# A change to a kernel

A Trainium2 kernel in raw Bass. Each change is traced through the code before it is run; then its result is given, and at the end why.

## The inputs

From the reference program:

~~~python
kernel_name = 'mk_adaln_d1_jaxref_r8_c98aa2'
~~~

The reference program's inputs, by name, type and shape:

~~~text
L0_attn_x: float32 [2, 2048, 128]
L0_attn_a_param: float32 [128]
L0_attn_w_in: float32 [8, 16, 16]
L0_attn_w_a: float32 [8, 16, 16]
L0_ffn_rw1: float32 [128, 512]
L0_ffn_rb1: float32 [512]
L0_ffn_rw2: float32 [512, 8]
L0_ffn_rb2: float32 [8]
L0_ffn_w1: float32 [8, 128, 512]
L0_ffn_b1: float32 [8, 512]
L0_ffn_w2: float32 [8, 512, 128]
L0_ffn_b2: float32 [8, 128]
L0_c: float32 [2, 128]
L0_wmod: float32 [128, 768]
~~~

## The kernel

This version passes the check below.

~~~python
from contextlib import ExitStack
import concourse.bass as bass
from concourse import mybir
ALU = mybir.AluOpType
ACT = mybir.ActivationFunctionType
AX = mybir.AxisListType
F32 = mybir.dt.float32
BF16 = mybir.dt.bfloat16
I32 = mybir.dt.int32
P = 128
EPS = 1e-5
GATE_FLOOR = 0.25
NEG_HUGE = -3.0e38
EULER = 2.718281828459045
def adaln_block(nc, x, a_param, w_in, w_a, rw1, rb1, rw2, rb2, w1, b1, w2, b2, c, wmod, out):
    B, T, D = x.shape
    NH, HB, _ = w_in.shape
    HID = rw1.shape[1]
    NE = rw2.shape[1]
    TOK = B * T
    NT = TOK // P
    GT = 4
    G = GT * P
    NG = TOK // G
    GPB = NG // B
    HC = HID // P
    TOPK = 2
    HALVES = 2
    SL = HALVES * P
    REG = TOK + SL
    ROW = D + 2
    WE = HID + HC
    U = 4
    TILES = (TOPK * TOK + NE * (SL - 1)) // SL
    KT = TOK // SL
    RG = 2
    RB = RG * GT
    NR = NG // RG
    assert D == P and HC == GT and B == 2 and NG == 8 and TILES >= 3 * U
    x_t = x.rearrange("b (n p) d -> p (b n) d", p=P)
    out_t = out.rearrange("b (n p) d -> p (b n) d", p=P)
    with ExitStack() as ctx:
        def sb(name, shape, dt=F32):
            return ctx.enter_context(nc.sbuf_tensor(name, shape, dt))
        def ps(name, shape, dt=F32):
            return ctx.enter_context(nc.psum_tensor(name, shape, dt))
        def sem(name):
            return ctx.enter_context(nc.semaphore(name))
        sorted_rows = nc.dram_tensor("sorted_rows", [NE * REG + SL, ROW], F32)
        expert_out = nc.dram_tensor("expert_out", [TOPK * TOK, D], F32)
        xs = sb("xs", [P, NT, D])
        wx_bd = sb("wx_bd", [P, P])
        wa_bd = sb("wa_bd", [P, P])
        rw1_s = sb("rw1_s", [P, HID])
        rw2_s = sb("rw2_s", [P, HC, NE])
        rb2_s = sb("rb2_s", [1, NE])
        w1_s = sb("w1_s", [P, NE * WE])
        w2_s = sb("w2_s", [P, NE * HC * D])
        wmod_s = sb("wmod_s", [P, 6 * D])
        NSM = B + 1 + HC + NE * HC
        small = sb("small", [NSM, P])
        smallT = sb("smallT", [P, NSM])
        cT = smallT[:, 0:B]
        apar = smallT[:, B:B + 1]
        rb1_s = smallT[:, B + 1:B + 1 + HC]
        b1_c = smallT[:, B + 1 + HC:NSM].rearrange("p (e h) -> p e h", h=HC)
        wx_c = sb("wx_c", [P, HB])
        wa_c = sb("wa_c", [P, HB])
        csil = sb("csil", [P, 3, B])
        csil_b = sb("csil_b", [P, B, P])
        softp = sb("softp", [P, 8])
        modc = sb("modc", [P, 6, B])
        gac = sb("gac", [P, 3, B])
        sbB = sb("sbB", [P, B, D])
        cbB = sb("cbB", [P, B, D])
        gbB = sb("gbB", [P, B, D])
        gbS = sb("gbS", [P, B, D])
        ident = sb("ident", [P, P])
        before = sb("before", [P, P], BF16)
        ones_bf = sb("ones_bf", [P, P], BF16)
        ones_row = sb("ones_row", [1, P])
        half_neg = sb("half_neg", [P, GT])
        euler = sb("euler", [P, RB])
        b2_in = sb("b2_in", [P, NE * D // P])
        b2_r = sb("b2_r", [P, 2, NE * D // P])
        b2_p = sb("b2_p", [P, 3, NE * D // P], BF16)
        b2_s = sb("b2_s", [3, NE * D], BF16)
        st1 = sb("st1", [P, NT, 6])
        mv1 = sb("mv1", [P, NT, 2])
        ve1 = sb("ve1", [P, NT])
        rs1 = sb("rs1", [P, NT])
        st2 = sb("st2", [P, NT, 6])
        mv2 = sb("mv2", [P, NT, 2])
        ve2 = sb("ve2", [P, NT])
        rs2 = sb("rs2", [P, NT])
        xn = sb("xn", [P, 2, GT, D])
        hT = sb("hT", [P, TOK])
        tx = sb("tx", [P, TOK])
        ta = sb("ta", [P, 2, G])
        av = sb("av", [P, TOK])
        qv = sb("qv", [P, TOK])
        yv = hT
        rows = sb("rows", [P, NT, TOPK, ROW])
        h2T = sb("h2T", [P, 2, G])
        hr = [z[:, 0:HC * G].rearrange("p (h t) -> p h t", h=HC) for z in (av, qv)]
        iota_i = sb("iota_i", [P, 256], I32)
        eid = sb("eid", [P, RB, NE])
        eid8 = sb("eid8", [P, RB, NE])
        ereg = sb("ereg", [P, RB, NE])
        lg = sb("lg", [P, RB, NE])
        t1 = sb("t1", [P, RB, NE])
        t2 = sb("t2", [P, RB, NE])
        mk = sb("mk", [P, TOPK, RB, NE])
        best = sb("best", [P, TOPK, RB])
        bidx = sb("bidx", [P, TOPK, RB])
        mboth = sb("mboth", [P, NT, NE], BF16)
        mcum = sb("mcum", [P, NR + 1, NE])
        mcum_b = sb("mcum_b", [P, NR + 1, NE], BF16)
        msum = sb("msum", [P, NE])
        dlt = sb("dlt", [P, 2, RB])
        edl = sb("edl", [P, 2, RB])
        prb = sb("prb", [P, 2, RB])
        slots = sb("slots", [P, RB, NE])
        slotf = sb("slotf", [P, TOPK, NT])
        sloti = sb("sloti", [P, TOPK, NT], I32)
        padr = sb("padr", [P, HALVES, ROW])
        cf = sb("cf", [1, NE])
        kslots = sb("kslots", [1, KT])
        tauf = sb("tauf", [1, TILES])
        cmpk = sb("cmpk", [1, NE, KT])
        te = sb("te", [1, NE])
        sinc = sb("sinc", [1, NE])
        one8 = sb("one8", [1, NE])
        cmpt = sb("cmpt", [1, TILES, NE])
        cmpu = sb("cmpu", [1, TILES, NE])
        tf = sb("tf", [1, 5, TILES])
        tab_row = sb("tab_row", [1, TILES], I32)
        tab_e = sb("tab_e", [1, TILES], I32)
        pad_f = sb("pad_f", [1, NE])
        pad_i = sb("pad_i", [1, NE], I32)
        spare = [0]
        def in_tx(n):
            spare[0] += n
            assert spare[0] <= TOK
            return tx[:, spare[0] - n:spare[0]]
        xr = in_tx(U * HALVES * ROW).rearrange("p (u n r) -> p u n r", u=U, n=HALVES)
        hsT = in_tx(2 * HC * SL).rearrange("p (r h t) -> p r h t", r=2, h=HC)
        yo = in_tx(2 * HALVES * D).rearrange("p (r n d) -> p r n d", r=2, n=HALVES)
        xT = h2T[:, :, 0:SL]
        w1_t = sb("w1_t", [P, 2, WE])
        y01 = av[:, 0:2 * TOPK * G].rearrange("p (r k n d) -> p r k n d", r=2, k=TOPK, d=D)
        fo = qv[:, 0:4 * G].rearrange("p (r k n d) -> p r k n d", r=2, k=2, d=D)
        bank = [ps(f"bank{i}", [P, 512]) for i in range(8)]
        def sems(*names):
            return [sem(n) for n in names]
        s_x = sems(*(f"s_x{g}" for g in range(NG)))
        s_small, s_wmod, s_wc, s_rw, s_w1, s_w2, s_b2in, s_b2s = sems(
            "s_small", "s_wmod", "s_wc", "s_rw", "s_w1", "s_w2", "s_b2in", "s_b2s")
        s_zero, s_ident, s_const, s_wsel, s_wbd, s_turned, s_cols, s_absa, s_ecs, s_esp, s_cs = sems(
            "s_zero", "s_ident", "s_const", "s_wsel", "s_wbd", "s_turned", "s_cols", "s_absa", "s_ecs",
            "s_esp", "s_cs")
        s_modc, s_modb, s_modok, s_softp, s_modrow, s_b2p, s_dve = sems(
            "s_modc", "s_modb", "s_modok", "s_softp", "s_modrow", "s_b2p", "s_dve")
        s_var1, s_rstd1, s_xn, s_xnT, s_hT, s_z, s_ta, s_exp, s_u, s_m, s_y, s_yT = sems(
            "s_var1", "s_rstd1", "s_xn", "s_xnT", "s_hT", "s_z", "s_ta", "s_exp", "s_u", "s_m", "s_y", "s_yT")
        s_res, s_var2, s_rstd2, s_h2, s_h2t, s_h2T, s_dup, s_rl1, s_hr, s_lg, s_lgc, s_mask, s_pos = sems(
            "s_res", "s_var2", "s_rstd2", "s_h2", "s_h2t", "s_h2T", "s_dup", "s_rl1", "s_hr", "s_lg", "s_lgc",
            "s_mask", "s_pos")
        s_dlt, s_edl, s_slot, s_disp, s_cnt, s_tab, s_pad = sems(
            "s_dlt", "s_edl", "s_slot", "s_disp", "s_cnt", "s_tab", "s_pad")
        s_xr = sems(*(f"s_xr{i}" for i in range(U)))
        s_txp, s_xT, s_w1t, s_l1, s_hs, s_l2, s_yo, s_fin = sems(
            "s_txp", "s_xT", "s_w1t", "s_l1", "s_hs", "s_l2", "s_yo", "s_fin")
        s_sc = sems(*(f"s_sc{i}" for i in range(U)))
        s_y01 = sems("s_y01a", "s_y01b")
        s_out = sems("s_outa", "s_outb")
        rows_i = rows[:, :, :, :].bitcast(I32)
        padr_i = padr[:, :, :].bitcast(I32)
        xr_i = xr.bitcast(I32)
        block = ctx.enter_context(nc.Block())
        def cols(g):
            return slice(g * G, (g + 1) * G)
        def tiles(g):
            return slice(g * GT, (g + 1) * GT)
        def blk(r):
            return slice(r * RB, (r + 1) * RB)
        PLAN = [stage.split(":") for stage in """
            ln1s:0 ln1s:1 setup:0 ln1n:0 ln1n:1 mod:0 ln1s:2 mod:1 gate:0 ln1n:2 ln1s:3 mod:2 gate:1 ln1n:3 mod:3
            gate:2 gate:3 late:0 mult:0 mult:1 mult:2 mult:3
            scan:0 scan:1 ln2s:0 scan:2 ln2s:1 scan:3 ln2s:2 ln2n:0 rout:0 ln2s:3 ln2n:1 ln1s:4 ln1s:5 logi:0
            rout:1 ln2n:2 ln1n:4 ln1s:6 ln1n:5 logi:1 ln2n:3 ln1s:7 top:0 mod:4 mod:5 pos:0 disp:0 disp:1
            gate:4 ln1n:6 mod:6 gate:5 ln1n:7 mod:7 gate:6 gate:7 mult:4 mult:5 mult:6 mult:7
            rout:2 scan:4 scan:5 logi:2 ln2s:4 scan:6 rout:3 ln2s:5 scan:7 logi:3 ln2s:6 ln2n:4 top:1 ln2s:7
            ln2n:5 rout:4 pos:1 disp:2 logi:4 rout:5 disp:3 ln2n:6 logi:5 ln2n:7 top:2 rout:6 pos:2 disp:4
            disp:5 logi:6 rout:7 logi:7 top:3 pos:3 disp:6 disp:7""".split()]
        PLAN = [(name, int(n)) for name, n in PLAN]
        def run(stages):
            for name, n in PLAN:
                if name in stages:
                    stages[name](n)
        TURNS = [(name, g) for name, g in PLAN if name in ("ln1n", "scan", "ln2n")]
        READ = {"ln1n": s_hT, "scan": s_res, "ln2n": s_h2T}
        READER = {"ln1n": "ln1n", "scan": "ln2s", "ln2n": "ln2n"}
        for (name, g), later in zip(TURNS, TURNS[2:]):
            assert PLAN.index((READER[name], g)) < PLAN.index(later), (name, g, later)
        def turn_bank(name, g):
            return bank[TURNS.index((name, g)) % 2]
        def wait_turn_bank(pe, name, g):
            n = TURNS.index((name, g))
            if n >= 2:
                before_name, before_g = TURNS[n - 2]
                pe.wait_ge(READ[before_name], before_g + 1)
        LOOPS = (TILES - 3) // U
        def expert_steps(eng, body, last):
            for s in range(U):
                body(s, s)
            with eng.Fori(1, LOOPS) as n:
                for u in range(U):
                    body(n * U + u, u)
            for s in range(LOOPS * U, last):
                body(s, s % U)
        def static(s):
            return isinstance(s, int)
        def rounds(s, u):
            return (s - u) // U + 1
        @block.sync
        def _(sp):
            sp.dma_start(xs[:, tiles(0), :], x_t[:, tiles(0), :]).then_inc(s_x[0], 16)
            sp.dma_start(wmod_s[:, :], wmod).then_inc(s_wmod, 16)
            for g in range(1, GPB):
                sp.dma_start(xs[:, tiles(g), :], x_t[:, tiles(g), :]).then_inc(s_x[g], 16)
            sp.dma_start(rw1_s[:, :], rw1).then_inc(s_rw, 16)
            sp.dma_start(rw2_s[:, :, :], rw2.rearrange("(c p) e -> p c e", p=P)).then_inc(s_rw, 16)
            sp.dma_start(rb2_s[:, :], rb2.rearrange("(a e) -> a e", a=1)).then_inc(s_rw, 16)
            sp.dma_start(b2_in[:, :], b2.rearrange("e (q n) -> (e q) n", q=P // NE)).then_inc(s_b2in, 16)
            for g in range(GPB, NG):
                sp.dma_start(xs[:, tiles(g), :], x_t[:, tiles(g), :]).then_inc(s_x[g], 16)
            for e in range(NE):
                sp.dma_start(w1_s[:, e * WE:e * WE + HID], w1[e]).then_inc(s_w1, 16)
                sp.dma_start(w2_s[:, e * HC * D:(e + 1) * HC * D].rearrange("p (c d) -> p c d", c=HC),
                             w2[e].rearrange("(c p) d -> p c d", p=P)).then_inc(s_w2, 16)
            sp.wait_ge(s_b2p, 1)
            for k in range(3):
                sp.dma_start(b2_s[k:k + 1, :], b2_p[:, k, :]).then_inc(s_b2s, 16)
            def padding(row):
                sp.dma_start(sorted_rows[row, :].rearrange("(n p) r -> p n r", p=P),
                             padr[:, :, :]).then_inc(s_pad, 16)
            sp.wait_ge(s_const, 8)
            padding(slice(NE * REG, NE * REG + SL))
            sp.wait_ge(s_tab, 1)
            for e in range(NE):
                padding(bass.ds(sp.value_load(pad_i[0:1, e:e + 1], min_val=e * REG, max_val=e * REG + TOK), SL))
            sp.wait_ge(s_pad, 16 * (NE + 1))
            sp.wait_ge(s_disp, 16 * TOPK * NT)
            def load(s, u):
                r = sp.value_load(tab_row[0:1, bass.ds(s, 1)], min_val=0, max_val=NE * REG)
                if not (static(s) and s < U):
                    sp.wait_ge(s_sc[u], 16 * HALVES * (rounds(s, u) - 1))
                sp.dma_start(xr[:, u, :, :], sorted_rows[bass.ds(r, SL), :]
                             .rearrange("(n p) r -> p n r", p=P)).then_inc(s_xr[u], 16)
            expert_steps(sp, load, TILES)
            for u in range(U):
                sp.wait_ge(s_sc[u], 16 * HALVES * ((TILES - 1 - u) // U + 1))
            for g in range(NG):
                if g >= 2:
                    sp.wait_ge(s_fin, g - 1)
                for k in range(TOPK):
                    sp.dma_start(y01[:, g % 2, k, :, :],
                                 expert_out[k * TOK + g * G:k * TOK + (g + 1) * G, :]
                                 .rearrange("(n p) d -> p n d", p=P)).then_inc(s_y01[g % 2], 16)
        @block.gpsimd
        def _(pool):
            p = nc.gpsimd
            p.memset(ident[:, :], 0.0).then_inc(s_zero, 1)
            p.memset(half_neg[:, :], -0.5).then_inc(s_const, 1)
            pool.wait_ge(s_zero, 1)
            p.affine_select(out=ident[:, :], in_=ident[:, :], compare_op=ALU.not_equal, fill=1.0,
                            base=0, pattern=[[-1, P]], channel_multiplier=1).then_inc(s_ident, 1)
            pool.wait_ge(s_wc, 32)
            for w_c, w_bd in ((wx_c, wx_bd), (wa_c, wa_bd)):
                blocks = w_bd[:, :].rearrange("p (h e) -> p h e", h=NH)
                ins = p.affine_select(out=blocks, in_=w_c[:, :].unsqueeze(1).to_broadcast([P, NH, HB]),
                                      compare_op=ALU.is_ge, fill=0.0, base=0, pattern=[[-HB, NH], [0, HB]],
                                      channel_multiplier=1)
            ins.then_inc(s_wsel, 1)
            pool.wait_ge(s_wsel, 1)
            for w_bd in (wx_bd, wa_bd):
                blocks = w_bd[:, :].rearrange("p (h e) -> p h e", h=NH)
                ins = p.affine_select(out=blocks, in_=blocks, compare_op=ALU.is_ge, fill=0.0, base=HB - 1,
                                      pattern=[[HB, NH], [0, HB]], channel_multiplier=-1)
            ins.then_inc(s_wbd, 1)
            def rstd1(g):
                pool.wait_ge(s_var1, g + 1)
                p.tensor_tensor(rs1[:, tiles(g)], ve1[:, tiles(g)], half_neg[:, :], ALU.pow).then_inc(s_rstd1, 1)
            def constants(_):
                p.memset(before[:, :], 1.0).then_inc(s_zero, 1)
                pool.wait_ge(s_zero, 2)
                p.affine_select(out=before[:, :], in_=before[:, :], compare_op=ALU.is_gt, fill=0.0,
                                base=0, pattern=[[1, P]], channel_multiplier=-1).then_inc(s_const, 1)
                p.memset(ones_bf[:, :], 1.0).then_inc(s_const, 1)
                p.memset(ones_row[:, :], 1.0).then_inc(s_const, 1)
                p.memset(euler[:, :], EULER).then_inc(s_const, 1)
                p.iota(iota_i[:, 0:RB * NE], pattern=[[0, RB], [1, NE]], base=0, channel_multiplier=0)
                p.iota(iota_i[0:1, 64:64 + KT], pattern=[[SL, KT]], base=0, channel_multiplier=0)
                p.iota(iota_i[0:1, 128:128 + TILES], pattern=[[1, TILES]], base=0,
                       channel_multiplier=0).then_inc(s_const, 1)
                for k in range(TOPK):
                    ins = p.iota(rows_i[:, :, k, D + 1], pattern=[[P, NT]], base=k * TOK, channel_multiplier=1)
                ins.then_inc(s_const, 1)
                p.memset(padr[:, :, :], 0.0).then_inc(s_zero, 1)
                pool.wait_ge(s_zero, 3)
                p.iota(padr_i[:, :, D + 1], pattern=[[P, HALVES]], base=TOPK * TOK,
                       channel_multiplier=1).then_inc(s_const, 1)
            def rstd2(g):
                pool.wait_ge(s_var2, g + 1)
                p.tensor_tensor(rs2[:, tiles(g)], ve2[:, tiles(g)], half_neg[:, :], ALU.pow).then_inc(s_rstd2, 1)
            def exp_delta(r):
                pool.wait_ge(s_dlt, r + 1)
                p.tensor_tensor(edl[:, r % 2, :], euler[:, :], dlt[:, r % 2, :], ALU.pow).then_inc(s_edl, 1)
            def dispatch(g):
                pool.wait_ge(s_slot, g // RG + 1)
                pool.wait_ge(s_dup, g + 1)
                for t in range(g * GT, (g + 1) * GT):
                    for k in range(TOPK):
                        p.indirect_dma_start(
                            sorted_rows[:, :], bass.IndirectOffsetOnAxis(ap=sloti[:, k, t:t + 1], axis=0),
                            rows[:, t, k, :], None).then_inc(s_disp, 16)
            run({"ln1s": rstd1, "late": constants, "ln2s": rstd2, "top": exp_delta, "disp": dispatch})
            last_row = pool.to_reg(TOPK * TOK - 1)
            for s in range(TILES):
                for n in range(HALVES):
                    pool.wait_ge(s_yo, HALVES * s + n + 1)
                    p.indirect_dma_start(
                        expert_out[:, :], bass.IndirectOffsetOnAxis(ap=xr_i[:, s % U, n, D + 1:D + 2], axis=0),
                        yo[:, s % 2, n, :], None, bounds_check=last_row, oob_is_err=False).then_inc(s_sc[s % U], 16)
        @block.scalar
        def _(act):
            act.dma_start(small[0:B, :], c).then_inc(s_small, 16)
            act.dma_start(small[B:B + 1, :], a_param.rearrange("(a p) -> a p", a=1)).then_inc(s_small, 16)
            act.dma_start(small[B + 1:B + 1 + HC, :], rb1.rearrange("(h p) -> h p", p=P)).then_inc(s_small, 16)
            act.dma_start(small[B + 1 + HC:NSM, :], b1.rearrange("e (h p) -> (e h) p", p=P)).then_inc(s_small, 16)
            act.dma_start(wx_c[:, :], w_in.rearrange("h d e -> (h d) e")).then_inc(s_wc, 16)
            act.dma_start(wa_c[:, :], w_a.rearrange("h d e -> (h d) e")).then_inc(s_wc, 16)
            act.wait_ge(s_cols, 1)
            nc.scalar.activation(csil[:, 0, :], cT, ACT.Exp, scale=-1.0).then_inc(s_ecs, 1)
            act.wait_ge(s_absa, 1)
            nc.scalar.activation(softp[:, 1:2], softp[:, 0:1], ACT.Exp, scale=-1.0).then_inc(s_esp, 1)
            def modulate(g):
                act.wait_ge(s_xnT, g + 1)
                if g == 0:
                    act.wait_ge(s_modok, 1)
                b = g // GPB
                nc.scalar.activation(hT[:, cols(g)], turn_bank("ln1n", g)[:, :], ACT.Identity,
                                     bias=modc[:, 0, b:b + 1], scale=gac[:, 0, b:b + 1]).then_inc(s_hT, 1)
            def gates(g):
                act.wait_ge(s_z, g + 1)
                nc.scalar.activation(tx[:, cols(g)], bank[2][:, :], ACT.Tanh, scale=0.5)
                nc.scalar.activation(ta[:, g % 2, :], bank[3][:, :], ACT.Tanh, scale=0.5).then_inc(s_ta, 1)
            def decay(g):
                if g == 0:
                    act.wait_ge(s_softp, 1)
                act.wait_ge(s_ta, g + 1)
                nc.scalar.activation(av[:, cols(g)], ta[:, g % 2, :], ACT.Exp, bias=softp[:, 6:7],
                                     scale=softp[:, 6:7])
                nc.scalar.activation(qv[:, cols(g)], ta[:, g % 2, :], ACT.Exp, bias=softp[:, 7:8],
                                     scale=softp[:, 7:8]).then_inc(s_exp, 1)
            def multiplier(g):
                act.wait_ge(s_u, g + 1)
                nc.scalar.activation(qv[:, cols(g)], qv[:, cols(g)], ACT.Sqrt, bias=gac[:, 2, 0:1],
                                     scale=-0.25).then_inc(s_m, 1)
            def router_copy(g):
                act.wait_ge(s_h2t, g + 1)
                if g >= 2:
                    act.wait_ge(s_rl1, HC * (g - 1))
                nc.scalar.copy(h2T[:, g % 2, :], turn_bank("ln2n", g)[:, :]).then_inc(s_h2T, 1)
                nc.scalar.copy(rows[:, tiles(g), 1, 0:D], rows[:, tiles(g), 0, 0:D]).then_inc(s_dup, 1)
            def router_silu(g):
                if g >= 2:
                    act.wait_ge(s_lg, g - 1)
                for h in range(HC):
                    act.wait_ge(s_rl1, HC * g + h + 1)
                    nc.scalar.activation(hr[g % 2][:, h, :], bank[4 + h % 2][:, :], ACT.Silu,
                                         bias=rb1_s[:, h:h + 1]).then_inc(s_hr, 1)
            def gates_and_decay(g):
                gates(g)
                decay(g)
            run({"ln1n": modulate, "gate": gates_and_decay, "mult": multiplier, "ln2n": router_copy,
                 "rout": router_silu})
            def hidden(s, u):
                for q in range(2):
                    act.wait_ge(s_l1, 2 * s + q + 1)
                    if q == 0 and not (static(s) and s < 2):
                        act.wait_ge(s_l2, 2 * (s - 1))
                    for h in (2 * q, 2 * q + 1):
                        ins = nc.scalar.activation(
                            hsT[:, u % 2, h, :], bank[2 + 2 * (u % 2) + q][:, (h % 2) * SL:(h % 2 + 1) * SL],
                            ACT.Silu, bias=w1_t[:, u % 2, HID + h:HID + h + 1])
                    ins.then_inc(s_hs, 1)
            expert_steps(act, hidden, TILES)
            for g in range(NG):
                act.wait_ge(s_fin, g + 1)
                act.dma_start(out_t[:, tiles(g), :], fo[:, g % 2, 1, :, :]).then_inc(s_out[g % 2], 16)
            for i in range(2):
                act.wait_ge(s_out[i], 16 * (NG // 2))
        @block.vector
        def _(dve):
            chain = [0]
            def link(ins):
                chain[0] += 1
                ins.then_inc(s_dve, 1)
                dve.wait_ge(s_dve, chain[0])
            v = nc.vector
            def stats(st, mv, ve, g, done):
                for t in range(g * GT, (g + 1) * GT):
                    ins = v.bn_stats(st[:, t, :], xs[:, t, :])
                link(ins)
                for t in range(g * GT, (g + 1) * GT):
                    ins = v.bn_aggr(mv[:, t, :], st[:, t, :])
                link(ins)
                v.tensor_scalar(ve[:, tiles(g)], mv[:, tiles(g), 1], EPS, None, ALU.add).then_inc(done, 1)
            def ln1_stats(g):
                dve.wait_ge(s_x[g], 16)
                stats(st1, mv1, ve1, g, s_var1)
            def ln1_norm(g):
                dve.wait_ge(s_rstd1, g + 1)
                if g >= 2:
                    dve.wait_ge(s_xnT, g - 1)
                for j in range(GT):
                    t = g * GT + j
                    ins = v.tensor_scalar(xn[:, g % 2, j, :], xs[:, t, :], mv1[:, t, 0:1], rs1[:, t:t + 1],
                                          ALU.subtract, ALU.mult)
                ins.then_inc(s_xn, 1)
            def setup(_):
                dve.wait_ge(s_turned, 1)
                v.tensor_copy(smallT[:, :], bank[7][:, 0:NSM]).then_inc(s_cols, 1)
                dve.wait_ge(s_cols, 1)
                v.scalar_tensor_tensor(softp[:, 0:1], apar, -1.0, apar, ALU.mult, ALU.max).then_inc(s_absa, 1)
                dve.wait_ge(s_ecs, 1)
                link(v.tensor_scalar(csil[:, 1, :], csil[:, 0, :], 1.0, None, ALU.add))
                link(v.reciprocal(csil[:, 2, :], csil[:, 1, :]))
                link(v.tensor_tensor(csil[:, 0, :], cT, csil[:, 2, :], ALU.mult))
                v.tensor_copy(csil_b[:, :, :], csil[:, 0, :].unsqueeze(2).to_broadcast([P, B, P])).then_inc(s_cs, 1)
                dve.wait_ge(s_modc, 1)
                link(v.tensor_copy(modc[:, :, :], bank[6][:, 0:6 * B].rearrange("p (i b) -> p i b", b=B)))
                v.memset(gac[:, 2, :], 0.25)
                v.tensor_scalar(gac[:, 0, :], modc[:, 1, :], 1.0, None, ALU.add).then_inc(s_modok, 1)
            def softplus():
                dve.wait_ge(s_esp, 1)
                link(v.tensor_scalar(softp[:, 2:3], softp[:, 1:2], 2.0, None, ALU.add))
                link(v.reciprocal(softp[:, 3:4], softp[:, 2:3]))
                link(v.tensor_tensor(softp[:, 2:3], softp[:, 1:2], softp[:, 3:4], ALU.mult))
                link(v.tensor_tensor(softp[:, 3:4], softp[:, 2:3], softp[:, 2:3], ALU.mult))
                link(v.tensor_scalar(softp[:, 4:5], softp[:, 3:4], 1 / 17, 1 / 15, ALU.mult, ALU.add))
                for k in range(13, 0, -2):
                    link(v.tensor_scalar(softp[:, 4:5], softp[:, 4:5], softp[:, 3:4], 1 / k, ALU.mult, ALU.add))
                link(v.tensor_scalar(softp[:, 5:6], apar, 0.0, 0.5, ALU.max, ALU.mult))
                link(v.tensor_scalar(softp[:, 4:5], softp[:, 4:5], softp[:, 2:3], softp[:, 5:6], ALU.mult, ALU.add))
                v.tensor_scalar(softp[:, 6:7], softp[:, 4:5], -8.0, None, ALU.mult)
                v.tensor_scalar(softp[:, 7:8], softp[:, 4:5], -16.0, None, ALU.mult).then_inc(s_softp, 1)
            def inputs_u(g):
                dve.wait_ge(s_exp, g + 1)
                v.tensor_scalar(qv[:, cols(g)], qv[:, cols(g)], 1.0, None, ALU.min).then_inc(s_u, 1)
                v.scalar_tensor_tensor(tx[:, cols(g)], tx[:, cols(g)], 1.0, hT[:, cols(g)],
                                       ALU.add, ALU.mult)
            def scan(g):
                b = g // GPB
                dve.wait_ge(s_m, g + 1)
                link(v.scalar_tensor_tensor(tx[:, cols(g)], tx[:, cols(g)], gac[:, 1, b:b + 1], qv[:, cols(g)],
                                            ALU.mult, ALU.mult))
                if g % GPB:
                    dve.wait_ge(s_y, g)
                init = 0.0 if g % GPB == 0 else yv[:, g * G - 1:g * G]
                v.tensor_tensor_scan(yv[:, cols(g)], av[:, cols(g)], tx[:, cols(g)], init,
                                     ALU.mult, ALU.add).then_inc(s_y, 1)
            def residual(g):
                dve.wait_ge(s_yT, g + 1)
                v.tensor_tensor(xs[:, tiles(g), :], turn_bank("scan", g)[:, :].rearrange("p (n d) -> p n d", d=D),
                                xs[:, tiles(g), :], ALU.add).then_inc(s_res, 1)
                dve.wait_ge(s_res, g + 1)
            def ln2_norm(g):
                b = g // GPB
                dve.wait_ge(s_rstd2, g + 1)
                for j in range(GT):
                    t = g * GT + j
                    ins = v.scalar_tensor_tensor(rows[:, t, 0, 0:D], xs[:, t, :], mv2[:, t, 0:1], cbB[:, b, :],
                                                 ALU.subtract, ALU.mult)
                link(ins)
                for j in range(GT):
                    t = g * GT + j
                    ins = v.scalar_tensor_tensor(rows[:, t, 0, 0:D], rows[:, t, 0, 0:D], rs2[:, t:t + 1],
                                                 sbB[:, b, :], ALU.mult, ALU.add)
                ins.then_inc(s_h2, 1)
            def top2(r):
                dve.wait_ge(s_lg, RG * (r + 1))
                v.tensor_copy(lg[:, :, :], bank[6][:, 0:RB * NE].rearrange("p (j e) -> p j e", e=NE)).then_inc(s_lgc, 1)
                dve.wait_ge(s_lgc, r + 1)
                for k in range(TOPK):
                    link(v.tensor_reduce(best[:, k, :], lg[:, :, :], AX.X, ALU.max))
                    link(v.tensor_tensor(t1[:, :, :], lg[:, :, :],
                                         best[:, k, :].unsqueeze(2).to_broadcast([P, RB, NE]), ALU.is_ge))
                    link(v.scalar_tensor_tensor(t2[:, :, :], t1[:, :, :], -float(NE), eid8[:, :, :],
                                                ALU.mult, ALU.add))
                    link(v.tensor_reduce(bidx[:, k, :], t2[:, :, :], AX.X, ALU.min))
                    link(v.tensor_tensor(mk[:, k, :, :], eid[:, :, :],
                                         bidx[:, k, :].unsqueeze(2).to_broadcast([P, RB, NE]), ALU.is_equal))
                    if k == 0:
                        link(v.scalar_tensor_tensor(lg[:, :, :], mk[:, 0, :, :], NEG_HUGE, lg[:, :, :],
                                                    ALU.mult, ALU.add))
                v.tensor_tensor(dlt[:, r % 2, :], best[:, 1, :], best[:, 0, :], ALU.subtract).then_inc(s_dlt, 1)
                link(v.tensor_tensor(mboth[:, blk(r), :], mk[:, 0, :, :], mk[:, 1, :, :], ALU.add))
                link(v.tensor_reduce(msum[:, :], mboth[:, blk(r), :].rearrange("p j e -> p e j"), AX.X, ALU.add))
                link(v.tensor_tensor(mcum[:, r + 1, :], mcum[:, r, :], msum[:, :], ALU.add))
                v.tensor_copy(mcum_b[:, r + 1, :], mcum[:, r + 1, :]).then_inc(s_mask, 1)
            def place(r):
                dve.wait_ge(s_edl, r + 1)
                link(v.tensor_scalar(prb[:, 0, :], edl[:, r % 2, :], 1.0, None, ALU.add))
                link(v.reciprocal(prb[:, 1, :], prb[:, 0, :]))
                v.tensor_copy(rows[:, blk(r), 0, D], prb[:, 1, :])
                v.tensor_tensor(rows[:, blk(r), 1, D], edl[:, r % 2, :], prb[:, 1, :], ALU.mult)
                dve.wait_ge(s_pos, r + 1)
                link(v.tensor_tensor(slots[:, :, :], bank[7][:, 0:RB * NE].rearrange("p (j e) -> p j e", e=NE),
                                     ereg[:, :, :], ALU.add))
                v.tensor_tensor(t1[:, :, :], slots[:, :, :], mk[:, 0, :, :], ALU.mult)
                link(v.tensor_tensor(t2[:, :, :], slots[:, :, :], mk[:, 1, :, :], ALU.mult))
                v.tensor_reduce(slotf[:, 0, blk(r)], t1[:, :, :], AX.X, ALU.add)
                link(v.tensor_reduce(slotf[:, 1, blk(r)], t2[:, :, :], AX.X, ALU.add))
                v.tensor_copy(sloti[:, :, blk(r)], slotf[:, :, blk(r)]).then_inc(s_slot, 1)
            def late(_):
                link(v.tensor_scalar(gac[:, 1, :], modc[:, 2, :], 0.0, 2.0, ALU.is_ge, ALU.mult))
                link(v.scalar_tensor_tensor(modc[:, 2, :], modc[:, 2, :], -1.0, modc[:, 2, :], ALU.mult, ALU.max))
                link(v.tensor_scalar(modc[:, 2, :], modc[:, 2, :], GATE_FLOOR, None, ALU.max))
                link(v.scalar_tensor_tensor(gac[:, 1, :], gac[:, 1, :], -1.0, modc[:, 2, :], ALU.add, ALU.mult))
                dve.wait_ge(s_modb, 1)
                for b in range(B):
                    m = bank[4 + b]
                    v.tensor_copy(sbB[:, b, :], m[:, 0:D])
                    v.tensor_scalar(cbB[:, b, :], m[:, D:2 * D], 1.0, None, ALU.add)
                    v.tensor_scalar(gbS[:, b, :], m[:, 2 * D:3 * D], 0.0, 2.0, ALU.is_ge, ALU.mult)
                    ins = v.tensor_copy(gbB[:, b, :], m[:, 2 * D:3 * D])
                ins.then_inc(s_modrow, 1)
                dve.wait_ge(s_modrow, 1)
                link(v.scalar_tensor_tensor(gbB[:, :, :], gbB[:, :, :], -1.0, gbB[:, :, :], ALU.mult, ALU.max))
                link(v.tensor_scalar(gbB[:, :, :], gbB[:, :, :], GATE_FLOOR, None, ALU.max))
                link(v.scalar_tensor_tensor(gbB[:, :, :], gbS[:, :, :], -1.0, gbB[:, :, :], ALU.add, ALU.mult))
                dve.wait_ge(s_b2in, 16)
                link(v.tensor_copy(b2_p[:, 0, :], b2_in[:, :]))
                link(v.tensor_tensor(b2_r[:, 0, :], b2_in[:, :], b2_p[:, 0, :], ALU.subtract))
                link(v.tensor_copy(b2_p[:, 1, :], b2_r[:, 0, :]))
                link(v.tensor_tensor(b2_r[:, 1, :], b2_r[:, 0, :], b2_p[:, 1, :], ALU.subtract))
                v.tensor_copy(b2_p[:, 2, :], b2_r[:, 1, :]).then_inc(s_b2p, 1)
                v.tensor_copy(w1_s[:, :].rearrange("p (e w) -> p e w", e=NE)[:, :, HID:WE], b1_c)
                constants()
            def constants():
                dve.wait_ge(s_const, 6)
                v.tensor_copy(eid[:, :, :], iota_i[:, 0:RB * NE].rearrange("p (j e) -> p j e", e=NE))
                v.tensor_copy(kslots[:, :], iota_i[0:1, 64:64 + KT])
                v.tensor_copy(tauf[:, :], iota_i[0:1, 128:128 + TILES])
                v.memset(mcum[:, 0, :], 0.0)
                v.memset(mcum_b[:, 0, :], 0.0)
                link(v.memset(one8[:, :], 1.0))
                v.tensor_scalar(eid8[:, :, :], eid[:, :, :], float(NE), None, ALU.add)
                link(v.tensor_scalar(ereg[:, :, :], eid[:, :, :], float(REG), None, ALU.mult))
            def gated_inputs(g):
                if g == 0:
                    softplus()
                inputs_u(g)
            def residual_stats(g):
                residual(g)
                stats(st2, mv2, ve2, g, s_var2)
            run({"ln1s": ln1_stats, "setup": setup, "ln1n": ln1_norm, "gate": gated_inputs, "late": late,
                 "scan": scan, "ln2s": residual_stats, "ln2n": ln2_norm, "top": top2, "pos": place})
            dve.wait_ge(s_cnt, 1)
            link(v.tensor_copy(cf[:, :], bank[7][0:1, 0:NE]))
            link(v.tensor_tensor(cmpk[:, :, :], cf[:, :].unsqueeze(2).to_broadcast([1, NE, KT]),
                                 kslots[:, :].unsqueeze(1).to_broadcast([1, NE, KT]), ALU.is_gt))
            link(v.tensor_reduce(te[:, :], cmpk[:, :, :], AX.X, ALU.add))
            link(v.tensor_tensor_scan(sinc[:, :], one8[:, :], te[:, :], 0.0, ALU.mult, ALU.add))
            link(v.tensor_tensor(cmpt[:, :, :], tauf[:, :].unsqueeze(2).to_broadcast([1, TILES, NE]),
                                 sinc[:, :].unsqueeze(1).to_broadcast([1, TILES, NE]), ALU.is_ge))
            link(v.tensor_tensor(cmpu[:, :, :], cmpt[:, :, :],
                                 te[:, :].unsqueeze(1).to_broadcast([1, TILES, NE]), ALU.mult))
            link(v.tensor_reduce(tf[:, 0, :], cmpt[:, :, :], AX.X, ALU.add))
            link(v.tensor_reduce(tf[:, 1, :], cmpu[:, :, :], AX.X, ALU.add))
            link(v.tensor_tensor(tf[:, 2, :], tauf[:, :], tf[:, 1, :], ALU.subtract))
            link(v.tensor_scalar(tf[:, 3, :], tf[:, 0, :], float(REG), None, ALU.mult))
            link(v.scalar_tensor_tensor(tf[:, 4, :], tf[:, 2, :], float(SL), tf[:, 3, :], ALU.mult, ALU.add))
            v.tensor_scalar(tab_row[:, :], tf[:, 4, :], float(NE * REG), None, ALU.min)
            v.tensor_scalar(tab_e[:, :], tf[:, 0, :], float(NE - 1), None, ALU.min)
            link(v.tensor_tensor(pad_f[:, :], cf[:, :], ereg[0:1, 0, :], ALU.add))
            v.tensor_copy(pad_i[:, :], pad_f[:, :]).then_inc(s_tab, 1)
            def prepare(s, u, e):
                dve.wait_ge(s_txp, s + 1)
                if not (static(s) and s < 2):
                    dve.wait_ge(s_l1, 2 * (s - 1))
                    dve.wait_ge(s_hs, 2 * (s - 1))
                v.tensor_copy(xT[:, u % 2, :], bank[u % 2][:, 0:SL]).then_inc(s_xT, 1)
                v.tensor_copy(w1_t[:, u % 2, :], w1_s[:, bass.ds(e * WE, WE)]).then_inc(s_w1t, 1)
            def scale_y(s, u):
                for n in range(HALVES):
                    dve.wait_ge(s_l2, HALVES * s + n + 1)
                    if n == 0 and not (static(s) and s < 2):
                        dve.wait_ge(s_sc[(u - 2) % U], 16 * HALVES * rounds(s - 2, (u - 2) % U))
                    v.tensor_scalar(yo[:, u % 2, n, :], bank[6 + n][:, 0:D], xr[:, u, n, D:D + 1], None,
                                    ALU.mult).then_inc(s_yo, 1)
            def expert_of(s):
                return dve.value_load(tab_e[0:1, bass.ds(s, 1)], min_val=0, max_val=NE - 1)
            def step(s, u):
                if not static(s) or s >= 1:
                    scale_y(s - 1, (u - 1) % U)
                if not static(s) or s + 1 < TILES:
                    prepare(s + 1, (u + 1) % U, expert_of(s + 1))
            dve.wait_ge(s_w1, 16 * NE)
            dve.wait_ge(s_tab, 1)
            prepare(0, 0, expert_of(0))
            expert_steps(dve, step, TILES + 1)
            for g in range(NG):
                b = g // GPB
                dve.wait_ge(s_y01[g % 2], 32 * (g // 2 + 1))
                if g >= 2:
                    dve.wait_ge(s_out[g % 2], 16 * (g // 2))
                f0 = fo[:, g % 2, 0, :, :]
                link(v.tensor_tensor(f0, y01[:, g % 2, 0, :, :], y01[:, g % 2, 1, :, :], ALU.add))
                link(v.tensor_tensor(f0, f0, gbB[:, b, :].unsqueeze(1).to_broadcast([P, GT, D]), ALU.mult))
                v.tensor_tensor(fo[:, g % 2, 1, :, :], f0, xs[:, tiles(g), :], ALU.add).then_inc(s_fin, 1)
        @block.tensor
        def _(pe):
            t = nc.tensor
            def transpose_group(dst, src):
                for j in range(GT):
                    ins = t.transpose(dst[:, j * P:(j + 1) * P], src(j), ident[:, :])
                return ins
            def modulation(_):
                pe.wait_ge(s_ident, 1)
                pe.wait_ge(s_small, 64)
                t.transpose(bank[7][:, 0:NSM], small[:, :], ident[0:NSM, 0:NSM]).then_inc(s_turned, 1)
                pe.wait_ge(s_cs, 1)
                pe.wait_ge(s_wmod, 16)
                for i in range(6):
                    ins = t.matmul(bank[6][:, i * B:(i + 1) * B], wmod_s[:, i * D:(i + 1) * D], csil[:, 0, :],
                                   start=True, stop=True)
                ins.then_inc(s_modc, 1)
                for b in range(B):
                    ins = t.matmul(bank[4 + b][:, 0:3 * D], csil_b[:, b, :], wmod_s[:, 3 * D:6 * D],
                                   start=True, stop=True)
                ins.then_inc(s_modb, 1)
            def xn_transpose(g):
                pe.wait_ge(s_xn, g + 1)
                wait_turn_bank(pe, "ln1n", g)
                transpose_group(turn_bank("ln1n", g), lambda j: xn[:, g % 2, j, :]).then_inc(s_xnT, 1)
            def gate_products(g):
                if g == 0:
                    pe.wait_ge(s_wbd, 1)
                pe.wait_ge(s_hT, g + 1)
                if g >= 1:
                    pe.wait_ge(s_ta, g)
                t.matmul(bank[2][:, :], wx_bd[:, :], hT[:, cols(g)], start=True, stop=True)
                t.matmul(bank[3][:, :], wa_bd[:, :], hT[:, cols(g)], start=True, stop=True).then_inc(s_z, 1)
            def y_transpose(g):
                pe.wait_ge(s_y, g + 1)
                wait_turn_bank(pe, "scan", g)
                transpose_group(turn_bank("scan", g),
                                lambda j: yv[:, g * G + j * P:g * G + (j + 1) * P]).then_inc(s_yT, 1)
            def h2_transpose(g):
                pe.wait_ge(s_h2, g + 1)
                wait_turn_bank(pe, "ln2n", g)
                transpose_group(turn_bank("ln2n", g), lambda j: rows[:, g * GT + j, 0, 0:D]).then_inc(s_h2t, 1)
            def router(g):
                if g == 0:
                    pe.wait_ge(s_rw, 48)
                    pe.wait_ge(s_modrow, 1)
                pe.wait_ge(s_h2T, g + 1)
                for h in range(HC):
                    n = HC * g + h
                    if n >= 2:
                        pe.wait_ge(s_hr, n - 1)
                    t.matmul(bank[4 + h % 2][:, :], rw1_s[:, h * P:(h + 1) * P], h2T[:, g % 2, :],
                             start=True, stop=True).then_inc(s_rl1, 1)
            def logits(g):
                pe.wait_ge(s_hr, HC * (g + 1))
                if g == 0:
                    pe.wait_ge(s_const, 6)
                if g >= RG and g % RG == 0:
                    pe.wait_ge(s_lgc, g // RG)
                for j in range(GT):
                    n = (g % RG) * GT + j
                    o = bank[6][:, n * NE:(n + 1) * NE]
                    for h in range(HC):
                        t.matmul(o, hr[g % 2][:, h, j * P:(j + 1) * P], rw2_s[:, h, :], start=(h == 0), stop=False)
                    ins = t.matmul(o, ones_row[:, :], rb2_s[:, :], start=False, stop=True)
                ins.then_inc(s_lg, 1)
            def positions(r):
                pe.wait_ge(s_mask, r + 1)
                if r >= 1:
                    pe.wait_ge(s_slot, r)
                for j in range(RB):
                    o = bank[7][:, j * NE:(j + 1) * NE]
                    t.matmul(o, ones_bf[:, :], mcum_b[:, r, :], start=True, stop=False)
                    for i in range(j):
                        t.matmul(o, ones_bf[:, :], mboth[:, r * RB + i, :], start=False, stop=False)
                    ins = t.matmul(o, before[:, :], mboth[:, r * RB + j, :], start=False, stop=True)
                ins.then_inc(s_pos, 1)
            run({"setup": modulation, "ln1n": xn_transpose, "mod": gate_products, "scan": y_transpose,
                 "ln2n": h2_transpose, "rout": router, "logi": logits, "pos": positions})
            pe.wait_ge(s_slot, NR)
            t.matmul(bank[7][:, 0:NE], ones_bf[:, :], mcum_b[:, NR, :], start=True, stop=True).then_inc(s_cnt, 1)
            pe.wait_ge(s_w2, 16 * NE)
            pe.wait_ge(s_b2s, 16 * 3)
            pe.wait_ge(s_tab, 1)
            def turn_x(s, u):
                pe.wait_ge(s_xr[u], 16 * rounds(s, u))
                if not (static(s) and s < 2):
                    pe.wait_ge(s_xT, s - 1)
                for n in range(HALVES):
                    ins = t.transpose(bank[u % 2][:, n * P:(n + 1) * P], xr[:, u, n, 0:D], ident[:, :])
                ins.then_inc(s_txp, 1)
            def layer1(s, u):
                pe.wait_ge(s_w1t, s + 1)
                for h in range(HC):
                    if h % 2 == 0 and not (static(s) and s < 2):
                        pe.wait_ge(s_hs, 2 * (s - 2) + h // 2 + 1)
                    ins = t.matmul(bank[2 + 2 * (u % 2) + h // 2][:, (h % 2) * SL:(h % 2 + 1) * SL],
                                   w1_t[:, u % 2, h * P:(h + 1) * P], xT[:, u % 2, :], start=True, stop=True)
                    if h % 2:
                        ins.then_inc(s_l1, 1)
            def layer2(s, u, e):
                pe.wait_ge(s_hs, 2 * (s + 1))
                for n in range(HALVES):
                    if not (static(s) and s < 1):
                        pe.wait_ge(s_yo, HALVES * (s - 1) + n + 1)
                    o = bank[6 + n][:, 0:D]
                    for h in range(HC):
                        t.matmul(o, hsT[:, u % 2, h, n * P:(n + 1) * P], w2_s[:, bass.ds(e * (HC * D) + h * D, D)],
                                 start=(h == 0), stop=False)
                    t.matmul(o, ones_bf[0:3, :], b2_s[:, bass.ds(e * D, D)], start=False, stop=True).then_inc(s_l2, 1)
            def expert_of(s):
                return pe.value_load(tab_e[0:1, bass.ds(s, 1)], min_val=0, max_val=NE - 1)
            turn_x(0, 0)
            def step(s, u):
                if not static(s) or s + 1 < TILES:
                    turn_x(s + 1, (u + 1) % U)
                if not static(s) or s < TILES:
                    layer1(s, u)
                if not static(s) or s >= 1:
                    layer2(s - 1, (u - 1) % U, expert_of(s - 1))
            expert_steps(pe, step, TILES + 1)
_INS = ['L0_attn_x', 'L0_attn_a_param', 'L0_attn_w_in', 'L0_attn_w_a', 'L0_ffn_rw1', 'L0_ffn_rb1', 'L0_ffn_rw2',
        'L0_ffn_rb2', 'L0_ffn_w1', 'L0_ffn_b1', 'L0_ffn_w2', 'L0_ffn_b2', 'L0_c', 'L0_wmod']
_OUTS = [((2, 2048, 128), 'float32')]
def kernel(**inputs):
    import numpy as _np
    import concourse.bacc as _bacc
    from concourse import mybir as _mybir
    from concourse.bass_utils import run_bass_kernel_spmd as _run
    nc = _bacc.Bacc("TRN2", target_bir_lowering=False, num_devices=1)
    arrays, args = {}, []
    for name in _INS:
        a = _np.ascontiguousarray(inputs[name])
        arrays[f"in_{name}_dram"] = a
        args.append(nc.dram_tensor(f"in_{name}_dram", a.shape, _mybir.dt.from_np(a.dtype), kind="ExternalInput").ap())
    for i, (shape, dtype) in enumerate(_OUTS):
        dt = _mybir.dt.from_np(_np.dtype(dtype))
        args.append(nc.dram_tensor(f"out_{i}_dram", shape, dt, kind="ExternalOutput").ap())
    adaln_block(nc, *args)
    r = _run(nc, [arrays], core_ids=[0])
    got = tuple(r.results[0][f"out_{i}_dram"] for i in range(len(_OUTS)))
    return got[0]
~~~

## The check

Each version is built for the chip and then run in the instruction-level simulator with its race detector on. The run must end, and the outputs must be finite and agree with the reference within bounds. A version can fail by a data race, a semaphore race, a deadlock, NaN or inf, wrong values, a read of memory that it has not written, or a refusal by the build. The simulator fills memory that was never written with NaN and refuses most reads of bytes that still belong to an earlier tile.

## Change 1, to the kernel above

~~~diff
--- before.py
+++ after.py
@@ -25,7 +25,7 @@
     GPB = NG // B
     HC = HID // P
     TOPK = 2
-    HALVES = 2
+    HALVES = 1
     SL = HALVES * P
     REG = TOK + SL
     ROW = D + 2
@@ -605,10 +605,10 @@
             def expert_of(s):
                 return dve.value_load(tab_e[0:1, bass.ds(s, 1)], min_val=0, max_val=NE - 1)
             def step(s, u):
+                if not static(s) or s + 1 < TILES:
+                    prepare(s + 1, (u + 1) % U, expert_of(s + 1))
                 if not static(s) or s >= 1:
                     scale_y(s - 1, (u - 1) % U)
-                if not static(s) or s + 1 < TILES:
-                    prepare(s + 1, (u + 1) % U, expert_of(s + 1))
             dve.wait_ge(s_w1, 16 * NE)
             dve.wait_ge(s_tab, 1)
             prepare(0, 0, expert_of(0))
~~~

### Trace

1. The diff, in order.
 - `HALVES = 2` becomes 1. It changes `SL`, `REG`, `TILES`, `KT`, `padr`, `xr`, `hsT`, `yo`, `xT`, the `kslots`/`tauf`/`cmp*`/`tf`/`tab_*` sizes, the use of bank 6/7 in the second layer, and the increments per tile on `s_l2`, `s_yo` and `s_sc`.
 - The vector `step` now runs `prepare(s + 1, ...)` before `scale_y(s - 1, ...)`. It touches `xT`, `w1_t`, `yo`, banks 0, 1 and 6, and `s_xT`, `s_w1t`, `s_yo`.

2. Sizes, with TOK 4096 and NE taken as 8. SL = 128, REG = 4224, KT = 32, TILES = (8192 + 8*127)//128 = 71. LOOPS = 68//4 = 17, so static trips are 0..3, the loop covers 4..67, and the tail is 68 up to 70 or 71. `iota_i` uses 64:96 and 128:199 of 256 columns. `in_tx` takes 520 + 1024 + 256 = 1800 of 4096. The small tables grow by about 3 KiB on a total near 193 KiB, against the roughly 208 KiB usable that the Trainium skill's SBUF page gives. Space holds.

3. Does the slot table remain right? `kslots` is 128*k and `te` becomes ceil(count/128). At most 71 tiles are used. Padding starts at `e * REG + count` and spans 128 rows, at most to the end of the region, while dispatch writes only positions below count. `padr_i` carries ids 8192+p, beyond `last_row`, so the scatter drops them. This holds.

4. Is bank 6 reused too early, since `bank[6 + n]` now has only n = 0? `layer2(s)` waits `s_yo >= HALVES * (s - 1) + n + 1` = s, which `scale_y(s-1)` supplies after reading the bank. At s = 0 the last reader is `top2(3)`, ahead of the `s_slot` wait on PE. Ordered.

5. First layer: `(h % 2) * SL` gives columns 0:256 of banks 2..5. `s_l1` still rises twice per tile (odd h), and `s_hs` twice per tile (q = 0, 1). The constants `2 * (s - 1)` on those two match. `s_sc` is scaled by HALVES on both sides: one scatter gives 16, and `load(4)` waits for 16. These close.

6. `s_l2` remains. PE increments it inside `for n in range(HALVES)`, once per tile now. The vector side waits `HALVES * s + n + 1`, which matches. ScalarE, in `hidden`, waits `act.wait_ge(s_l2, 2 * (s - 1))` with a literal 2. Does that still mean "layer2 through tile s-2"? By hand:
 - `hidden(2)` waits for 2, so layer2(0) and layer2(1). layer2(1) needs `s_hs >= 4`, given by `hidden(1)`, and `s_yo >= 1`. Reachable.
 - `hidden(3)` waits for 4, so layer2(0) to layer2(3). layer2(3) begins with `pe.wait_ge(s_hs, 2 * (s + 1))` = 8, and `s_hs` reaches 8 only at the end of `hidden(3)`.

7. Can another increment supply the fourth count? `s_l2` is raised only in `layer2`. After layer2(2) it is 3, since `s_hs` is 6 after `hidden(2)`. PE continues to step 4: `turn_x(5)`, `layer1(4)` needing `s_w1t >= 5` and `s_hs` of 5 and 6, then layer2(3), which blocks on 8 with `s_hs` at 6. ScalarE blocks at `hidden(3)`, q = 0. It is a closed cycle, independent of timing and data.

8. Does the vector swap block sooner? DVE order is prepare(0), prepare(1), prepare(2), scale_y(0), prepare(3), scale_y(1), prepare(4), scale_y(2). prepare(2) needs `s_txp >= 3`, `s_l1 >= 2`, `s_hs >= 2`. `turn_x(2)` sits in PE step 1, preceded only by `layer1(0)`, needs `s_xT >= 1`, and does not need `scale_y(0)`. prepare(3) needs `s_txp >= 4`: PE step 2, after layer2(0). prepare(4) needs `s_hs >= 6`, reached by `hidden(2)`. The swap adds no cycle.

9. Does the swap open a race before the block? `prepare(s+1)` overwrites `xT` and `w1_t` last read by layer1(s-1) and hidden(s-1), and the waits `s_l1 >= 2*s` and `s_hs >= 2*s` cover both. `scale_y(2)` waits `s_sc[0] >= 16` before reusing `yo` slot 0. `xr` slot 0 is reloaded only after the scatter of tile 0. Nothing unordered appears in tiles 0..4.

10. Weighing: shapes, space and table arithmetic hold, and the reorder is covered. The `s_l2` wait on ScalarE is certain to be unsatisfiable at tile 3, before any output is written. The forecast is a hang, with ScalarE at `s_l2 >= 4` and PE at `s_hs >= 8`.

Verdict before the run: it deadlocks (chance of passing: 2 in 100).

### Result

The version deadlocked.

~~~text
DeadlockException: Deadlock detected!
simulate(): machine quiescent with 10 timeline(s) still parked — deadlock:
  Core 0: ACT waits for PE, PE waits for ACT.
  The program has branches, so an instruction said to be still to come may never run.
  Core 0: ACT is stuck at I-1059 (Activation, kernel.py:395): s_l2 (Sem175) is 3 and must be >= 4. PE I-3135 (Matmult, kernel.py:734) would add 1, but comes 10 instructions after I-3100, where PE is stuck; 7 more instructions would add to it.
  Core 0: PE is stuck at I-3100 (EventSemaphore, just before kernel.py:732): s_hs (Sem174) is 6 and must be >= 8. ACT I-1060 (Activation, kernel.py:395) would add 1, but comes 1 instruction after I-1059, where ACT is stuck; 15 more instructions would add to it.
  Core 0: DVE is stuck at I-2028 (TensorCopy, kernel.py:596): s_hs (Sem174) is 6 and must be >= 8. ACT I-1060 (Activation, kernel.py:395) would add 1, but comes 1 instruction after I-1059, where ACT is stuck; 15 more instructions would add to it.
  Core 0: SP is stuck at I-3613 (FusedRegOps, just before kernel.py:259): s_sc3 (Sem181) is 0 and must be >= 16. PL I-709 (DMACopy, kernel.py:333) would add 16, but PL is st
~~~

## Trying a fix

Steps 6 and 7 found it: ACT holds s_l2 at 3 against 4, PE holds s_hs at 6 against 8. The literal 2 in `hidden` outlived the old HALVES; it must be HALVES. The 2s on s_l1 and s_hs count bank pairs and stay.

~~~diff
--- before.py
+++ after.py
@@ -391,5 +391,5 @@
                     act.wait_ge(s_l1, 2 * s + q + 1)
                     if q == 0 and not (static(s) and s < 2):
-                        act.wait_ge(s_l2, 2 * (s - 1))
+                        act.wait_ge(s_l2, HALVES * (s - 1))
                     for h in (2 * q, 2 * q + 1):
                         ins = nc.scalar.activation(
~~~

`hidden(s)` now waits for layer2 through tile s-2, the last reader of its `hsT` slot, so `hidden(3)` passes at 2. Tiles beyond 4 now run for the first time, with the swapped order: `prepare(s+1)` needs `hidden(s-1)` and `turn_x(s+1)`, which need nothing later than `scale_y(s-3)`. The loop covers tiles 4 to 67, and the tail closes at 71. A hidden fault in scatter or padding is a small remaining risk. Chance of passing: 92 in 100.

The patched version passed the check.

The run confirms the cure: the check passes with `HALVES = 1` and the vector swap both kept, so nothing is given up and no order is added. The swap was not tested alone, and the patched version was not run on a chip. In the forecast, "Tiles beyond 4 now run for the first time" is false: `turn_x(5)` had already run in the failing version, while `hidden(3)` had not.

## Why change 1 failed

The rule comes from the code: a wait target must count the increments per tile. `layer2` raises `s_l2` `HALVES` times per tile, so `HALVES * (s - 1)` asks for layer2(0) through layer2(s-2). With `HALVES = 2` the literal equalled that value, which protected the passing kernel.

A chip would hang too (not run): the Trainium skill's page on debugging hangs names unsatisfiable semaphore waits as a usual cause.

The trace in hindsight. The forecast of a hang was right, and steps 6 and 7 decided it. One slip is in step 8: that `turn_x(2)` is "preceded only by `layer1(0)`" is false, since `turn_x(0)` and `turn_x(1)` precede it as well; its conclusion stands, because neither needs `scale_y(0)`. Step 2 rested on an `NE` of 8; the deadlock does not depend on it. The patched version keeps both the swap and `HALVES = 1`, so the doubts about space, padding, the slot table, bank 6 and the reorder in steps 2 to 5, 8 and 9 are settled for the check only.

To carry over. When a constant that sets how many times a loop increments a semaphore changes, recompute every wait on that semaphore on every engine, and look for literals equal to the constant's old value. Test each at the first trip where the target exceeds what earlier tiles can supply, and check too that no target is now so low that its waiter passes early.
